# A change to a kernel

A Trainium2 kernel in raw Bass. Each change is traced through the code before it is run; then its result is given, and at the end why.

## The inputs

From the reference program:

~~~python
kernel_name = 'mk_hybrid_d4_jaxref_r8_c849c6'
~~~

The reference program's inputs, by name, type and shape:

~~~text
L0_attn_a_x: float32 [2, 1024, 128]
L0_attn_a_Wq: float32 [128, 128]
L0_attn_a_bq: float32 [128]
L0_attn_a_Wk: float32 [128, 128]
L0_attn_a_bk: float32 [128]
L0_attn_a_Wv: float32 [128, 128]
L0_attn_a_bv: float32 [128]
L0_attn_a_Wo: float32 [128, 128]
L0_attn_a_bo: float32 [128]
L0_attn_b_Wq: float32 [128, 128]
L0_attn_b_Wk: float32 [128, 32]
L0_attn_b_Wv: float32 [128, 32]
L0_attn_b_Wo: float32 [128, 128]
L0_ffn_w1: float32 [128, 512]
L0_ffn_b1: float32 [512]
L0_ffn_w2: float32 [512, 128]
L0_ffn_b2: float32 [128]
L1_attn_a_ln1_w: float32 [128]
L1_attn_a_ln1_b: float32 [128]
L1_attn_a_conv_w: float32 [128, 1, 4]
L1_attn_a_conv_b: float32 [128]
L1_attn_a_qk_w: float32 [128, 128]
L1_attn_a_v_w: float32 [128, 128]
L1_attn_a_g_w: float32 [128, 128]
L1_attn_a_g_b: float32 [128]
L1_attn_a_o_w: float32 [128, 128]
L1_attn_a_onorm_w: float32 [128]
L1_attn_a_onorm_b: float32 [128]
L1_attn_a_gamma_attn: float32 [16, 1, 1]
L1_attn_a_ln2_w: float32 [128]
L1_attn_a_ln2_b: float32 [128]
L1_attn_a_gate_w: float32 [512, 128]
L1_attn_a_up_w: float32 [512, 128]
L1_attn_a_down_w: float32 [128, 512]
L1_attn_a_gamma1: float32 [128]
L1_attn_a_gamma2: float32 [128]
L1_attn_b_Wq: float32 [128, 128]
L1_attn_b_bq: float32 [128]
L1_attn_b_Wk: float32 [128, 128]
L1_attn_b_bk: float32 [128]
L1_attn_b_Wv: float32 [128, 128]
L1_attn_b_bv: float32 [128]
L1_attn_b_Wo: float32 [128, 128]
L1_attn_b_bo: float32 [128]
L1_ffn_wqkv: float32 [2, 128, 1536]
L1_ffn_q_scale: float32 [2, 64]
L1_ffn_k_scale: float32 [2, 64]
L1_ffn_wo: float32 [2, 512, 128]
L1_ffn_ln_g: float32 [2, 128]
L1_ffn_ln_b: float32 [2, 128]
L1_ffn_w1: float32 [2, 128, 682]
L1_ffn_b1: float32 [2, 682]
L1_ffn_w2: float32 [2, 341, 128]
L1_ffn_b2: float32 [2, 128]
L2_attn_a_Wq: float32 [128, 128]
L2_attn_a_bq: float32 [128]
L2_attn_a_Wk: float32 [128, 128]
L2_attn_a_bk: float32 [128]
L2_attn_a_Wv: float32 [128, 128]
L2_attn_a_bv: float32 [128]
L2_attn_a_Wo: float32 [128, 128]
L2_attn_a_bo: float32 [128]
L2_attn_b_ln_g: float32 [128]
L2_attn_b_ln_b: float32 [128]
L2_attn_b_sq_w: float32 [128, 128]
L2_attn_b_sq_b: float32 [128]
L2_attn_b_srw_w: float32 [128, 128]
L2_attn_b_srw_b: float32 [128]
L2_attn_b_res_scale: float32 [1]
L2_attn_b_in_proj_w: float32 [128, 512]
L2_attn_b_conv_w: float32 [256, 4]
L2_attn_b_conv_b: float32 [256]
L2_attn_b_x_proj_w: float32 [256, 40]
L2_attn_b_dt_w: float32 [8, 256]
L2_attn_b_dt_b: float32 [256]
L2_attn_b_A_log: float32 [256, 16]
L2_attn_b_D: float32 [256]
L2_attn_b_out_proj_w: float32 [256, 128]
L2_ffn_W_fc: float32 [512, 128]
L2_ffn_ln_w: float32 [512]
L2_ffn_ln_b: float32 [512]
L2_ffn_W_proj: float32 [128, 512]
L3_attn_a_Wq: float32 [8, 128, 128]
L3_attn_a_bq: float32 [8, 128]
L3_attn_a_Wk: float32 [8, 128, 128]
L3_attn_a_bk: float32 [8, 128]
L3_attn_a_Wv: float32 [8, 128, 128]
L3_attn_a_bv: float32 [8, 128]
L3_attn_a_Wo: float32 [8, 128, 128]
L3_attn_a_bo: float32 [8, 128]
L3_attn_a_g1: float32 [8, 128]
L3_attn_a_be1: float32 [8, 128]
L3_attn_a_g2: float32 [8, 128]
L3_attn_a_be2: float32 [8, 128]
L3_attn_a_W1: float32 [8, 128, 512]
L3_attn_a_c1: float32 [8, 512]
L3_attn_a_W2: float32 [8, 512, 128]
L3_attn_a_c2: float32 [8, 128]
L3_attn_a_gf: float32 [128]
L3_attn_a_bef: float32 [128]
L3_attn_b_theta_log: float32 [64]
L3_attn_b_nu_log: float32 [64]
L3_attn_b_gamma_log: float32 [64]
L3_attn_b_B_re: float32 [64, 128]
L3_attn_b_B_im: float32 [64, 128]
L3_attn_b_C_re: float32 [128, 64]
L3_attn_b_C_im: float32 [128, 64]
L3_attn_b_D: float32 [128]
L3_ffn_ln1_scale: float32 [128]
L3_ffn_ln1_shift: float32 [128]
L3_ffn_wq: float32 [128, 128]
L3_ffn_wk: float32 [128, 128]
L3_ffn_wv: float32 [128, 128]
L3_ffn_wo: float32 [128, 128]
L3_ffn_bo: float32 [128]
L3_ffn_ln2_scale: float32 [128]
L3_ffn_ln2_shift: float32 [128]
L3_ffn_gate_w: float32 [128, 8]
L3_ffn_w1: float32 [8, 128, 256]
L3_ffn_w2: float32 [8, 128, 256]
L3_ffn_w3: float32 [8, 256, 128]
~~~

## The kernel

This version passes the check below. Parts that the changes do not touch are left out, as marked.

~~~python
import numpy as np
import concourse.bass as bass
from concourse import mybir
from contextlib import ExitStack
F32 = mybir.dt.float32
BF16 = mybir.dt.bfloat16
I32 = mybir.dt.int32
ACT = mybir.ActivationFunctionType
ALU = mybir.AluOpType
AX = mybir.AxisListType
PLAN = ["L0a", "L0f", "L0b", "L0f", "L1a", "L1f0", "L1f1", "L1b", "L1f0", "L1f1", "L2a", "L2f", "L2m", "L2f",
        "L3a0", "L3a1", "L3a2", "L3a3", "L3a4", "L3a5", "L3a6", "L3a7", "L3f", "L3l", "L3f"]
# ... lines 13 to 18 left out
def const_arrays():
# ... lines 20 to 27 left out
    return [("C", eye - np.float32(1 / 128)), ("AVG", np.full((128, 128), 1 / 128, np.float32)),
            ("ONE", np.ones((128, 128), np.float32)), ("I", eye), ("BLK8", blk(8)), ("BLK8C", blkc(8)), ("BLK64C", blkc(64)),
# ... lines 30 to 35 left out
def half_arrays():
# ... lines 37 to 43 left out
    return [("I", np.eye(128)), ("LOWQ", np.where(k <= i, 0, NEG)), ("LOWK", np.where(i <= k, 0, NEG)),
# ... lines 45 to 183 left out
def places(plan):
    at, where = 0, {}
    for sec in ["CST"] + plan:
# ... lines 187 to 189 left out
        for n, c, _ in layout(sec, None):
# ... lines 191 to 204 left out
    def on(self, key):
        return (None, 0) if COUNTING[0] else self.at[key]
# ... lines 207 to 210 left out
class Flags:
    def __init__(self, nc, ctx):
        self.nc, self.ctx, self.all, self.lines, self.engine = nc, ctx, {}, {}, None
# ... lines 214 to 217 left out
    def line_of(self, name):
        called = name if name in LINES else name.split("_")[0] + "_" + self.engine
# ... lines 220 to 233 left out
    def wait_ge(self, sem, value):
        if self.seen.get(id(sem), 0) < value:
            self.seen[id(sem)] = value
            self.e.wait_ge(sem, value)
def deal(places, items):
    return {item: places[n % len(places)] for n, item in enumerate(items)}
def drain(steps):
    for _ in steps:
# ... lines 242 to 248 left out
    wide = lambda p: (min(512, 128 * (p[1] + 1) - p[3]) if causal else 512) + 90
# ... lines 250 to 305 left out
def program(nc, plan, wall, half, pad, xin, out):
    where, _ = places(plan)
    ctx = ExitStack()
    with ctx:
        def sb(name, n):
            return ctx.enter_context(nc.sbuf_tensor(name, [128, n], F32))
# ... lines 312 to 316 left out
        H16 = ctx.enter_context(nc.sbuf_tensor("H16", [128, 1320], BF16))
# ... lines 318 to 324 left out
        PS = ctx.enter_context(nc.psum_tensor("PS", [128, 4096], F32))
        F = Flags(nc, ctx)
# ... lines 327 to 330 left out
        free = {}
        order = {causal: attention_order(causal) for causal in (False, True)}
        units_of = {causal: attention_units(causal) for causal in (False, True)}
        def bank(k, n=512):
            return PS[:, 512 * k:512 * k + n]
# ... lines 336 to 342 left out
        H = {"I": H16[:, 0:128], "LOWQ": H16[:, 128:256], "LOWK": H16[:, 256:384], "BAND": H16[:, 384:512], "BAND0": H16[:, 512:640],
             "EXP8": H16[0:48, 640:768], "EXP64": H16[0:24, 768:1280], "J8": H16[0:24, 1280:1288], "J32": H16[0:96, 1288:1320]}
# ... lines 345 to 363 left out
        def ln_pe(e, w, k, src, ready, chunks, A, B, sq=(0, 1, 2, 3), gap=0):
            for c in chunks:
# ... lines 366 to 368 left out
                for i in range(4):
                    if len(chunks) == 4:
                        t = mm(e, bank(A[c])[:, ts_(i)], (src[:, ts_(4 * c + i)], C("C")))
                    else:
                        t = e.transpose(bank(A[c])[:, ts_(i)], src[:, ts_(4 * c + i)], C("I"))
                t.then_inc(*F.ln_turned.up((k, c)))
                free[A[c]] = F.ln_normal.on((k, c))
            for _ in range(2 + gap):
                yield
            for c in chunks:
                w.wait_ge(*F.ln_normal.on((k, c)))
                w.wait_ge(*free[B[c]])
                for i in range(4):
                    t = e.transpose(bank(B[c])[:, ts_(i)], slot_of(sq[c])[:, ts_(i)], C("I"))
# ... lines 383 to 389 left out
        def ln_act(e, w, k, dst, chunks, A, B, g=None, b=None, sq=(0, 1, 2, 3), gap=0):
# ... lines 391 to 394 left out
            for _ in range(2 + gap):
# ... lines 396 to 403 left out
        def ln_dve(e, w, k, chunks, A, sq=(0, 1, 2, 3), gap=0):
# ... lines 405 to 419 left out
            for c in chunks:
                sums, mean, _ = ln_stats(c)
# ... lines 422 to 430 left out
            for c in chunks:
                _, mean, rstd = ln_stats(c)
# ... lines 433 to 436 left out
            for _ in range(2 + gap):
                yield
        def ln_pool(e, w, k, chunks, gap=0):
            share = 1.0 / 128.0 if len(chunks) == 4 else 1.0
            for c in chunks:
                _, mean, rstd = ln_stats(c)
# ... lines 443 to 446 left out
            for _ in range(3 + gap):
# ... lines 448 to 458 left out
        def twin_pe(e, w, s):
# ... lines 460 to 465 left out
            for inner in (1, 0):
                for c in ALL:
# ... lines 468 to 470 left out
                    for i in range(4):
                        t = e.transpose(twin_bank(c, inner)[:, ts_(i)], twin_slot(c, inner)[:, ts_(i)], C("I"))
# ... lines 473 to 541 left out
        def turned(e, p, f, n=16):
            for i in range(4):
                t = mm(e, p[0:3 * n, ts_(i)], (thirds(f, n)[:, i, :], H["I"]))
# ... lines 545 to 588 left out
        def la_pe(e, w, k, n, ready, W, chunks, banks, own, ones, added):
            pairs, bs, at = la_places(k, chunks, banks)
            _, _, _, _, num, rows = la_slots(chunks, own)
# ... lines 592 to 639 left out
            for c in chunks:
                b = at["turn", c]
                w.wait_ge(*F.la_rows.on((k, c)))
                mm(e, bank(b), (H["EXP8"], turned_rows(slot_of(rows[c])))).then_inc(*F.la_wide.up((k, c)))
# ... lines 644 to 656 left out
        def la_act(e, w, k, W, chunks, banks, own):
# ... lines 658 to 687 left out
            for _ in range(4):
# ... lines 689 to 810 left out
        def narrow_dve(e, w, k, c, banks, add):
            for _ in range(4):
# ... lines 813 to 896 left out
        def attention_pe(e, w, s, V, vhead, causal, wo, added):
            units = units_of[causal]
            for kind, n, *args in order[causal]:
                if kind == "max":
# ... lines 901 to 914 left out
                    if diag:
                        for g in range(2):
                            e.matmul(bank(ring(n + g))[:, m - 128:m], H["I"], H["LOWQ"], start=False, stop=True).then_inc(
# ... lines 918 to 920 left out
                if kind == "rows":
# ... lines 922 to 925 left out
                    for q2 in range(2):
                        for r2 in range(2):
                            l = MBT[:, 512 * ((i // 2) % 2) + 256 * q2 + 128 * r2:512 * ((i // 2) % 2) + 256 * q2 + 128 * r2 + 67]
                            t = mm(e, p[0:67, 256 * r2 + 128 * q2:256 * r2 + 128 * q2 + 128], (l, H["I"]))
                    t.then_inc(*F.at_max_turned.up((s, k, i)))
                    free[ring(n)] = F.at_max_rows.on((s, k, i))
                if kind == "front":
# ... lines 933 to 936 left out
                    sv = PS[:, 512 * ks:512 * ks + 1024].rearrange("p (j t) -> p j t", j=2)
# ... lines 938 to 944 left out
                    if diag:
                        for g in range(2):
                            t = e.matmul(sv[:, g, off:off + 128], H["I"], H["LOWK"], start=False, stop=True)
# ... lines 948 to 968 left out
                if kind == "finish":
# ... lines 970 to 973 left out
                    for i in range(4):
                        t = e.transpose(bank(p)[:, ts_(i)], slot(qc)[:, ts_(i)], C("I"))
                    t.then_inc(*F.at_sums_turned.up((s, k, qc)))
                    free[p] = F.at_divided.on((s, k, qc))
                if kind == "turn":
# ... lines 979 to 981 left out
                    for i in range(4):
                        t = e.transpose(bank(p)[:, ts_(i)], ATT[:, 4 * c + i, :], C("I"))
# ... lines 984 to 991 left out
        def attention_act(e, w, s, scale, causal):
            units = units_of[causal]
            for kind, n, *args in order[causal]:
# ... lines 995 to 1000 left out
                if kind == "front":
# ... lines 1002 to 1005 left out
                    sv = PS[:, 512 * ks:512 * ks + 1024].rearrange("p (j t) -> p j t", j=2)
# ... lines 1007 to 1099 left out
        ROPE = [("wq", "wqs", "cq", "sq", QP), ("wk", "wks", "ck", "sk", KP)]
# ... lines 1101 to 1121 left out
        def l0b_dve(e, w, s, W):
            w.wait_ge(*x_ready(s - 1, 3))
            e.memset(V4, 1.0).then_inc(*F.v_ones.up(s))
            for j in range(9):
                if j < 8:
                    c, side = divmod(j, 2)
                    _, _, tc, tsn, _ = ROPE[side]
# ... lines 1129 to 1243 left out
        def l1a_pe(e, w, s, W):
# ... lines 1245 to 1269 left out
            for c in ALL:
                w.wait_ge(*F.conv_rows.on((s, c)))
                mm(e, bank(c), (H["EXP8"], turned_rows(slot(4 + c)))).then_inc(*F.conv_wide.up((s, c)))
# ... lines 1273 to 1308 left out
        def l1a_dve(e, w, s, W):
# ... lines 1310 to 1338 left out
            first = slice(0, 1024)
            w.wait_ge(*F.conv_gate.on((s, 1)))
            w.wait_ge(*F.conv_v_copied.on((s, 1)))
            e.tensor_tensor(s1[:, first], v[:, first], g[:, first], ALU.mult).then_inc(*F.dve_step.up())
            w.wait_ge(*F.dve_step.newest())
            e.tensor_tensor(s1[:, first], s1[:, first], dec, ALU.mult).then_inc(*F.conv_decayed.up((s, 0)))
# ... lines 1345 to 1383 left out
                    for b in range(2):
                        w.wait_ge(*F.conv_rdecay.on(s))
                        w.wait_ge(*F.conv_k_unit.on((s, 2 * b + 1)))
                        e.tensor_tensor(h[:, 1024 * b:1024 * b + 1024], rdec, KPAD[:, b, 1:1025], ALU.mult).then_inc(*F.conv_scaled.up((s, b)))
                drain(ln_pool(e, w, (s, k), ALL))
            for c in ALL:
                w.wait_ge(*F.conv_x2.on((s, c)))
                e.tensor_tensor(X[:, cs(c)], X[:, cs(c)], x1[:, cs(c)], ALU.add).then_inc(*x_done[c].up(s))
        QH = big(2, 2).rearrange("p (r z t) -> p r z t", r=4, z=2)
        KH = big(4, 2).rearrange("p (r z t) -> p r z t", r=4, z=2)
        VH = big(6, 2).rearrange("p (t n) -> p t n", t=8)
        KB = big(8)[:, 0:256].rearrange("p (r t) -> p r t", r=4)
        VX = VXT[:, :].rearrange("p (t n) -> p t n", t=4)
        GH = [AR[:, 17152 + 512 * m:17664 + 512 * m] for m in range(3)]
        PW = [AR[:, 18688 + 256 * i:18944 + 256 * i].rearrange("p (g t) -> p g t", g=2) for i in range(4)]
        PTR = [AR[:, 19712 + 256 * i:19968 + 256 * i].rearrange("p (g t) -> p g t", g=2) for i in range(3)]
        PARTS = [AR[:, 22528 + 512 * i:23040 + 512 * i] for i in range(2)]
        OB = AR[:, 23552:25600].rearrange("p (r t) -> p r t", r=4)
        RN = SM[:, 128:256]
        NM = [SM[:, 8 + 8 * i:14 + 8 * i] for i in range(8)]
        PROJ = [("q", "sq", "sqs", "tqc", "tqs", QH), ("k", "sk", "sks", "tkc", "tks", KH)]
        ITEMS = [(r, z) for z in (1, 0) for r in range(4)]
        SLOTS = range(-16, 142)
        UNITS = 128
        def ln_slot(q):
            return 16 * q + 30 if q < 7 else 134
        def gate_slot(q):
            return 16 * q + 39 if q < 6 else (133, 138)[q - 6]
        def down_slot(q):
            return gate_slot(q) + (2 if q == 6 else 1)
        def l1f_dense(slot_):
            g, n = slot_ // 16 + 1, slot_ % 16
            first, second = [], []
            if 3 <= g and slot_ - 3 in [ln_slot(q) for q in range(8)]:
                first += [("back", q, 0) for q in range(8) if ln_slot(q) + 3 == slot_]
            if g < 8:
                for j, at in enumerate((0, 1, 2, 3, 5, 6, 9, 10)):
                    if n == at:
                        first += [("a", g, j)]
                second = [("norm", g, j) for j, at in enumerate((2, 3, 4, 4, 6, 7, 10, 11)) if n == at] + second
                if n == 11:
                    first += [("turn", g, 0)]
                wide = 12 if g else 13
                if n in (wide, wide + 1):
                    first += [("wide", g, 2 * (n - wide))]
                    second += [("wide", g, 2 * (n - wide) + 1)]
                second += [("v", g, j) for j, at in enumerate((8, 11, 14, 15) if g else (8, 11, 12, 12)) if n == at]
            for q in range(8):
                if slot_ == 16 * q + 20:
                    first += [("wo", q, 0)]
                if slot_ == ln_slot(q):
                    second += [("ln", q, 0)]
                if slot_ == gate_slot(q):
                    first += [("gate", q, 0), ("up", q, 0), ("gate", q, 1)]
                    second += [("up", q, 1), ("gate", q, 2), ("up", q, 2)]
                if slot_ == down_slot(q):
                    first += [("down", q, 0)]
            return first, second
        def l1f_banks():
            items = [x for u in SLOTS for part in l1f_dense(u) for x in part if x[0] not in ("norm", "ln", "back")]
            return deal((5, 6, 7), items)
        def unit(u):
            g, n = u // 16, u % 16
            return g, n // 4, n % 4
        def shift_act(e, w, k, src, ready, c):
            w.wait_ge(*ready)
            copy(e, big(1)[0:64, cs(c)], src[0:64, cs(c)]).then_inc(*F.half_copied.up(k))
        def shift_dve(e, w, k, src, ready, c):
            h, first = big(1), 512 * c + (1 if c % 2 == 0 else 0)
            w.wait_ge(*ready)
            if c % 2 == 0:
                e.memset(h[64:128, 512 * c:512 * c + 1], 0.0)
            e.tensor_copy(h[64:128, first:512 * c + 512], src[64:128, first - 1:512 * c + 511]).then_inc(*F.half_shifted.up(k))
        def score_at(u):
            return bank(u % 2, 256).rearrange("p (g t) -> p g t", g=2)
        TURNED = bank(2, 256).rearrange("p (g t) -> p g t", g=2)
        def l1f_weights(s):
            views = [weights(s), weights(s + 1)]
            return lambda g: views[g // 4]
        def l1f_pe(e, w, s, W0):
# ... lines 1464 to 1469 stand in the diff
                    c, Wg = g % 4, W(g)
                    if x in at:
                        k = at[x]
                        if name == "a" and j == 0:
                            w.wait_ge(*F.half_copied.on((s, 0, g)))
                            w.wait_ge(*F.half_shifted.on((s, 0, g)))
                        if name == "turn":
                            w.wait_ge(*F.head_parts.on((s, g)))
                        if name == "wide":
                            w.wait_ge(*F.head_rows.on((s, g)))
                        if name == "wo":
                            w.wait_ge(*F.win_o.on((s, g, 3)))
                        if name == "gate":
# ... lines 1483 to 1488 stand in the diff
                        mm(e, bank(k), (Wg(PROJ[z][0])[:, ts_(r)], h[:, cs(c)])).then_inc(*F.head_mm.up((s, g, j)))
                        free[k] = F.head_cos.on((s, g, j))
                    if name == "norm":
                        r, z = ITEMS[j]
                        w.wait_ge(*F.head_squared.on((s, g, j)))
                        if j % 4 == 0:
                            w.wait_ge(*free[4])
                        for i in range(4):
                            n = 32 * z + 8 * i + 2 * r
                            t = mm(e, bank(4)[:, n:n + 2], (slot(j % 4)[:, ts_(i)], C("BLK64C")))
                        t.then_inc(*F.head_norm.up((s, g, j)))
                        free[4] = F.head_norm_max.on((s, g, z))
                    if name == "v":
                        mm(e, bank(k), (h[:, ts_(4 * c + j)], Wg("v"))).then_inc(*F.head_v.up((s, g, j)))
                        free[k] = F.head_v_copied.on((s, g, j))
                    if name == "turn":
                        turned(e, bank(k), PARTS[g % 2], 8).then_inc(*F.head_turned.up((s, g)))
                        free[k] = F.head_rows.on((s, g))
                    if name == "wide":
                        mm(e, bank(k), (H["EXP64"][:, ts_(j)], turned_rows(PARTS[g % 2], 8))).then_inc(*F.head_wide.up((s, g, j)))
                        free[k] = F.head_k.on((s, g, j))
                    if name == "wo":
                        mm(e, bank(k), *[(Wg("wo")[:, ts_(r)], OB[:, r, :]) for r in range(4)]).then_inc(*F.win_wo.up((s, g)))
                        free[k] = F.win_x1.on((s, g))
                    if name == "ln":
                        next(norm[g])
                    if name == "back":
                        drain(norm[g])
                    if name == "gate":
                        mm(e, bank(k), (Wg("w1")[:, 384 + 128 * j:512 + 128 * j], h[:, cs(c)])).then_inc(*F.geglu_gate.up((s, g, j)))
                        free[k] = F.geglu_bent.on((s, g, j))
                    if name == "up":
                        mm(e, bank(k), (Wg("w1")[:, ts_(j)], h[:, cs(c)])).then_inc(*F.geglu_up.up((s, g, j)))
                        free[k] = F.geglu_h.on((s, g, j))
                    if name == "down":
                        mm(e, bank(k), *[(Wg("w2")[:, ts_(m)], GH[m]) for m in range(3)]).then_inc(*F.geglu_down.up((s, g)))
                        free[k] = F.geglu_x.on((s + g // 4, c))
            def scores(u, g):
                c, r, i = unit(u)
                z, sv, top, P = c % 2, score_at(u), c % 2 == 0 and i == 0, slice(64 * g, 64 * g + 64)
                q, k = QH[P, r, z, ts_(i)], KH[P, r, z, :]
                if g == 0:
                    e.matmul(bank(u % 2, 256), H["I"], H["BAND0" if top else "BAND"].unsqueeze(1).to_broadcast([128, 2, 128]), start=True, stop=False)
                e.matmul(sv[0:64, g, 0:64], q[:, 0:64], k[:, 128 * i:128 * i + 64], start=False, stop=(g == 1 and top))
                if not top:
                    e.matmul(sv[0:64, g, 64:128], q[:, 0:64], k[:, 128 * i - 64:128 * i] if i else KB[P, r, :], start=False, stop=(g == 1))
                return e.matmul(sv[64:128, g, :], q[:, 64:128], k[:, ts_(i)], start=False, stop=(g == 1))
            def values(u):
                c, r, i = unit(u)
                tb, tile, rows = PTR[u % 3], 4 * (c % 2) + i, slice(0, 64 if c % 2 == 0 and i == 0 else 128)
                for g in range(2):
                    d, o = slice(128 * r + 64 * g, 128 * r + 64 * g + 64), bank(3)[64 * g:64 * g + 64, ts_(i)]
                    e.matmul(o[:, 64:128], VH[:, tile, d], tb[:, g, 64:128], start=True, stop=True)
                    t = e.matmul(o[:, 0:64], VX[rows, i, d], tb[rows, g, 0:64], start=True, stop=True)
                return t
            def fill(n):
                w.wait_ge(*free[0])
                for _ in range(n):
                    e.matmul(bank(0), H["I"], H16[:, 0:512], start=True, stop=True)
            for u in SLOTS:
                first, second = l1f_dense(u)
                if u == 48:
                    begin(w, s + 1)
                if 0 <= u < UNITS:
                    g, r, i = unit(u)
                    if i == 0 and r == 0:
                        w.wait_ge(*F.head_k.on((s, g, 3)))
                        w.wait_ge(*F.head_sum.on((s, g, 7)))
                    if i == 0 and g % 2:
                        w.wait_ge(*F.head_tail.on((s, g)))
                    w.wait_ge(*(free[u] if u < 2 else F.win_exp.on((s, u - 2))))
                    scores(u, 0).then_inc(*F.win_score_one.up((s, u)))
                if 0 <= u - 4 < UNITS:
                    g, r, i = unit(u - 4)
                    w.wait_ge(*F.win_pt.on((s, u - 4)))
                    if i == 0:
                        w.wait_ge(*F.head_v_copied.on((s, g, 3)))
                        w.wait_ge(*free[3])
                    w.wait_ge(*F.win_vx.on((s, g, i)))
                    values(u - 4).then_inc(*F.win_pv.up((s, u - 4)))
                if 0 <= u < UNITS:
                    w.wait_ge(*F.win_score_one.on((s, u)))
                    scores(u, 1).then_inc(*F.win_score.up((s, u)))
                if 0 <= u - 4 < UNITS:
                    g, r, i = unit(u - 4)
                    if i == 3:
                        free[3] = F.win_o.on((s, g, r))
# ... lines 1576 to 1583 stand in the diff
                if u == -2:
                    fill(12)
                dense(second)
                if u == -1:
                    fill(8)
            free[0], free[1] = F.win_exp.on((s, UNITS - 2)), F.win_exp.on((s, UNITS - 1))
            free[2] = F.win_pt.on((s, UNITS - 1))
        def l1f_act(e, w, s, W0):
            h, x1, at, W = big(1), big(10), l1f_banks(), l1f_weights(s)
            norm = {q: ln_act(e, w, (s, q), h, [q % 4], {q % 4: 4}, {q % 4: 4}, W(q)("lg"), W(q)("lb"), {q % 4: 12 + (q + 1) % 2}) for q in range(8)}
            for c in ALL:
                shift_act(e, w, (s, 0, c), big(0), F.ln_out.on((s, c)), c)
            for u in SLOTS:
                first, second = l1f_dense(u)
                if u == 48:
                    begin(w, s + 1)
                if 0 <= u < UNITS:
                    g, r, i = unit(u)
                    nm, pw, sv = NM[u % 8], PW[u % 4], score_at(u)
                    rq = RN[:, 64 * (g % 2) + 8 * i + 2 * r:64 * (g % 2) + 8 * i + 2 * r + 2]
                    w.wait_ge(*F.win_bias.on((s, u)))
                    if u >= 4:
                        w.wait_ge(*F.win_turned.on((s, u - 4)))
                    for z in range(2):
                        t = e.activation(pw[:, z, :], sv[:, z, :], ACT.Exp, bias=nm[:, 2 + z:3 + z], scale=rq[:, z:z + 1], accum_out=nm[:, 4 + z:5 + z])
                    t.then_inc(*F.win_exp.up((s, u)))
                if 0 <= u - 4 < UNITS and u % 4 == 3:
                    g, r, i = unit(u - 4)
                    w.wait_ge(*F.win_pv.on((s, u - 4)))
                    if r == 0 and g:
                        w.wait_ge(*F.win_wo.on((s, g - 1)))
                    copy(e, OB[:, r, :], bank(3)).then_inc(*F.win_o.up((s, g, r)))
                for x in first + second:
                    name, g, j = x
                    if name == "a":
                        if 8 * g + j >= 4:
                            w.wait_ge(*F.head_norm.on((s, g, j - 4) if j >= 4 else (s, g - 1, j + 4)))
                        w.wait_ge(*F.head_mm.on((s, g, j)))
                        if 8 * g + j >= 2:
                            w.wait_ge(*swap_in[(j - 2) % 4].on((s, g, j - 2) if j >= 2 else (s, g - 1, j + 6)))
                        copy(e, RAW[j % 2], bank(at[x])).then_inc(*F.head_raw.up((s, g, j)))
                        e.activation(slot(j % 4), bank(at[x]), ACT.Square).then_inc(*F.head_squared.up((s, g, j)))
                    if name == "v":
                        w.wait_ge(*F.head_v.on((s, g, j)))
                        if g >= 2 and j == 3:
                            w.wait_ge(*F.win_vx.on((s, g - 1, 0)))
                        copy(e, VH[:, 4 * (g % 2) + j, :], bank(at[x])).then_inc(*F.head_v_copied.up((s, g, j)))
                    if name == "turn":
                        w.wait_ge(*F.head_turned.on((s, g)))
                        copy(e, turned_rows(PARTS[g % 2], 8), bank(at[x])[0:24, :]).then_inc(*F.head_rows.up((s, g)))
                    if name == "back":
                        drain(norm[g])
                    if name == "gate":
                        w.wait_ge(*F.geglu_gate.on((s, g, j)))
                        if g:
                            w.wait_ge(*F.geglu_down.on((s, g - 1)))
                        e.activation(GH[j], bank(at[x]), ACT.Gelu, bias=W(g)("b1")[:, 3 + j:4 + j]).then_inc(*F.geglu_bent.up((s, g, j)))
                for q in range(8):
                    if u == 16 * q + 21:
                        shift_act(e, w, (s, 1, q), x1, F.win_x1.on((s, q)), q % 4)
                    if u == down_slot(q) + 1 and q < 4:
                        shift_act(e, w, (s, 0, q + 4), big(0), F.geglu_x.on((s, q)), q)
        def l1f_dve(e, w, s, W0):
            x, h, x1, at, W = big(0), big(1), big(10), l1f_banks(), l1f_weights(s)
            norm = {q: ln_dve(e, w, (s, q), [q % 4], {q % 4: 4}, {q % 4: 12 + (q + 1) % 2}) for q in range(8)}
            roots = {}
            for c in ALL:
                shift_dve(e, w, (s, 0, c), x, F.ln_out.on((s, c)), c)
            def gated(items):
                for name, g, j in items:
                    if name == "up":
                        w.wait_ge(*F.geglu_up.on((s, g, j)))
                        w.wait_ge(*F.geglu_bent.on((s, g, j)))
                        stt(e, GH[j], bank(at[name, g, j]), W(g)("b1")[:, j:j + 1], GH[j], ALU.add, ALU.mult).then_inc(*F.geglu_h.up((s, g, j)))
            for u in SLOTS:
                if u == 48:
                    begin(w, s + 1)
                if 0 <= u < UNITS:
                    g, r, i = unit(u)
                    nm, rq = NM[u % 8], RN[:, 64 * (g % 2) + 8 * i + 2 * r:64 * (g % 2) + 8 * i + 2 * r + 2]
# ... lines 1664 to 1672 left out
                first, second = l1f_dense(u - 1) if u > -16 else ([], [])
                for item in first + second:
                    name, g, j = item
                    c = g % 4
                    if name == "a":
                        r, z = ITEMS[j]
                        _, scale, _, table, _, dst = PROJ[z]
# ... lines 1680 to 1706 left out
                for name, g, j in l1f_dense(u - 2)[0] if u > -15 else []:
                    if name == "a":
                        _, _, scale, _, table, _ = PROJ[ITEMS[j][1]]
                        w.wait_ge(*swap_in[j % 4].on((s, g, j)))
                        stt(e, slot(4 + j % 4), slot(4 + j % 4), W(g)(scale), W(g)(table)[:, cs(g % 2)], ALU.mult, ALU.mult).then_inc(*F.head_sin.up((s, g, j)))
                first, second = l1f_dense(u)
                gated(first)
                if 0 <= u - 2 < UNITS:
# ... lines 1715 to 1717 left out
                    e.tensor_copy(PTR[(u - 2) % 3], TURNED).then_inc(*F.win_pt.up((s, u - 2)))
# ... lines 1719 to 1739 left out
        def l1f_pool(e, w, s, W0):
            for u in SLOTS:
# ... lines 1742 to 1745 left out
                first, second = l1f_dense(u - 1) if u > -16 else ([], [])
# ... lines 1747 to 1784 left out
        def l2a_pe(e, w, s, W):
# ... lines 1786 to 1799 left out
            for u in range(len(ROWS) + 2):
                if u < len(ROWS):
                    b, i = ROWS[u]
                    ks, wide = 2 * (u % 2), 128 * (i + 1)
                    sc = PS[:, 512 * ks:512 * ks + 1024]
# ... lines 1805 to 1810 left out
                    e.matmul(sc[:, wide - 128:wide], H["I"], H["LOWQ"], start=False, stop=True).then_inc(*F.one_score.up((s, u)))
                    free[ks] = free[ks + 1] = F.one_exp.on((s, u))
                if 1 <= u <= len(ROWS):
# ... lines 1814 to 1817 left out
                    for z in range(i + 1):
                        t = e.transpose(PS[:, 2048 + 128 * z:2176 + 128 * z], PROB[(u - 1) % 3][:, ts_(z)], C("I"))
# ... lines 1820 to 1829 left out
        def l2a_act(e, w, s, W):
# ... lines 1831 to 1839 left out
            for u in range(len(ROWS) + 2):
                if u < len(ROWS):
# ... lines 1842 to 1846 left out
                    e.activation(PROB[u % 3][:, 0:wide], PS[:, 512 * ks:512 * ks + wide], ACT.Exp, bias=SM[:, 60 + u:61 + u], scale=sc,
                                 accum_out=SM[:, 80 + u:81 + u]).then_inc(*F.one_exp.up((s, u)))
                if 1 <= u <= len(ROWS):
# ... lines 1850 to 1853 left out
                    copy(e, PROBT[(u - 1) % 2][:, 0:wide], PS[:, 2048:2048 + wide]).then_inc(*F.one_pt.up((s, u - 1)))
# ... lines 1855 to 1858 left out
        def l2a_dve(e, w, s, W):
            sc = float(np.float32(128.0) ** np.float32(-0.5))
            for u, (b, i) in enumerate(ROWS):
# ... lines 1862 to 1864 left out
                e.tensor_reduce(nm, PS[:, 512 * ks:512 * ks + wide], AX.X, ALU.max, negate=True).then_inc(*F.dve_step.up())
# ... lines 1866 to 1888 left out
        def l2f_pe(e, w, s, W):
# ... lines 1890 to 1896 left out
            for c, step in l2f_skew():
# ... lines 1898 to 1919 left out
                if step == 3:
                    w.wait_ge(*F.wide_rstd.on((s, c)))
                    w.wait_ge(*free[k])
                    for i in range(4):
                        t = mm(e, bank(k)[:, ts_(i)], (SV[:, 16 + 4 * c + i:17 + 4 * c + i].to_broadcast([128, 128]), C("I")))
# ... lines 1925 to 2012 left out
        DA = PS[:, 2048:3072]
# ... lines 2014 to 2016 left out
        PB_, PC_ = PS[:, 0:1024], PS[:, 1024:2048]
        MY = PS[:, 3072:4096]
        STEPS = [(b, d, j) for b in range(2) for d in range(2) for j in range(16)]
        def l2m_pe(e, w, s, W):
# ... lines 2021 to 2054 left out
            for k in range(-2, len(STEPS) + 1):
                if 0 <= k < len(STEPS):
# ... lines 2057 to 2059 left out
                    for o in range(2):
                        t = mm(e, PC_[:, cs(o)], (H["J32"][:, 16 + j:17 + j].to_broadcast([96, 128]), BC[0:96, 1024 * b + 512 * o:1024 * b + 512 * o + 512]))
                    t.then_inc(*F.ssm_c.up((s, k)))
                    free[2] = free[3] = F.ssm_hc.on((s, k))
                if k + 2 < len(STEPS):
# ... lines 2065 to 2067 left out
                    for o in range(2):
                        t = mm(e, PB_[:, cs(o)], (H["J32"][:, j:j + 1].to_broadcast([96, 128]), BC[0:96, 1024 * b + 512 * o:1024 * b + 512 * o + 512]))
                    t.then_inc(*F.ssm_b.up((s, k + 2)))
                    free[0] = free[1] = F.ssm_b_copied.on((s, k + 2))
                if k >= 1:
# ... lines 2073 to 2077 left out
                    for o in range(2):
                        t = e.matmul(MY[:, cs(o)], C("I"), DB[(k - 1) % 4][:, cs(o)], start=(j == 0), stop=(j == 15))
# ... lines 2080 to 2292 left out
        def layers_pool(e, w, s0, c):
            yield from ln_pool(e, w, (s0, "in"), [c])
            for l in range(8):
                for _ in range(9):
                    yield
                yield from ln_pool(e, w, (s0 + l, "a"), [c], 2)
                for _ in range(5):
# ... lines 2300 to 2336 left out
        def l3f_pe(e, w, s, W):
# ... lines 2338 to 2346 left out
            for kind, *at in MOE_STEPS:
# ... lines 2348 to 2360 left out
                if kind == "turn":
                    c = at[0]
                    w.wait_ge(*F.moe_weight_parts.on(s))
                    for i in range(4):
                        t = mm(e, bank(k)[0:24, ts_(i)], (WP[:, 4 * c + i, :], H["I"]))
                    t.then_inc(*F.moe_weight_turned.up((s, c)))
                    free[k] = F.moe_weight_rows.on((s, c))
                if kind == "weight":
# ... lines 2369 to 2371 left out
                    mm(e, bank(k), (H["J8"][:, x:x + 1].to_broadcast([24, 128]), WT[0:24, cs(c)])).then_inc(*F.moe_weight.up((s, u)))
# ... lines 2373 to 2562 left out
        def load(e, s):
            b0, nb, _ = where[plan[s]]
# ... lines 2565 to 2571 left out
        def sp_main(e):
            w, F.engine = Waits(e), "sp"
            b0, nb, _ = where["CST"]
            e.dma_start(CS[:, :], wall[:, b0:b0 + nb]).then_inc(*F.consts_in.up("full", 16))
            e.dma_start(H16[:, :], half[:, :]).then_inc(*F.consts_in.up("half", 16))
# ... lines 2577 to 2656 left out
        def _(e):
            sp_main(e)
        @block.tensor
        def _(e):
            pe_main(e)
        @block.scalar
        def _(e):
            act_main(e)
        @block.vector
        def _(e):
            dve_main(e)
        @block.gpsimd
        def _(e):
            pool_main(e)
def kernel(**inputs):
# ... lines 2672 to 2676 left out
    for sec, (begin, _, names) in where.items():
# ... lines 2678 to 2682 left out
    half = np.concatenate([a for _, a in consts], 1).astype(ml_dtypes.bfloat16)
# ... lines 2684 to 2694 left out
~~~

## The check

Each version is built for the chip and then run in the instruction-level simulator with its race detector on. The run must end, and the outputs must be finite and agree with the reference within bounds. A version can fail by a data race, a semaphore race, a deadlock, NaN or inf, wrong values, a read of memory that it has not written, or a refusal by the build. The simulator fills memory that was never written with NaN and refuses most reads of bytes that still belong to an earlier tile. The race detector takes semaphore waits and drains, with what follows from them, as order. Queue order serves between TensorE's matmuls and transposes, except in the row-tile case below; on another engine it does not order a compute instruction's write after an earlier compute instruction's read, whatever the distance. It also counts as data races, when nothing orders them, two engines on one PSUM bank and 32-partition quadrant, reads included; two matmuls from different row tiles of one tiling mode into one bank and quadrant; and two Pool instructions in which different Q7 cores both read or both write the same 16 partitions, the cores being counted from each operand's start partition. A wait on an engine's compute instruction covers its earlier compute instructions. Most reads of SBUF or PSUM bytes last written under another tensor's name are refused, padding included.

## Change 1, to the kernel above

~~~diff
--- before.py
+++ after.py
@@ -1464,6 +1464,9 @@
             h, at, W = big(1), l1f_banks(), l1f_weights(s)
             shifted = lambda q: lambda c: [F.half_copied.on((s, 1, q)), F.half_shifted.on((s, 1, q))]
             norm = {q: ln_pe(e, w, (s, q), h, shifted(q), [q % 4], {q % 4: 4}, {q % 4: 4}, {q % 4: 12 + (q + 1) % 2}) for q in range(8)}
+            def keep(k, n):
+                for _ in range(n):
+                    e.matmul(PS[:, 512 * k + 256:512 * k + 512], H["I"], H16[:, 0:256], start=True, stop=True)
             def dense(items):
                 for x in items:
                     name, g, j = x
@@ -1483,6 +1486,8 @@
                             w.wait_ge(*F.ln_out.on(((s, g), c)))
                         if name == "down":
                             w.wait_ge(*F.geglu_h.on((s, g, 2)))
+                        if name == "wide" and j == 3:
+                            keep(3, 8)
                         w.wait_ge(*free[k])
                     if name == "a":
                         r, z = ITEMS[j]
@@ -1576,8 +1581,10 @@
                 dense(first)
                 if 0 <= u - 2 < UNITS:
                     pw = PW[(u - 2) % 4]
+                    w.wait_ge(*(F.win_pt.on((s, u - 3)) if u >= 3 else free[2]))
+                    if (u < 112 and not first) or u >= 124:
+                        keep(2, 4)
                     w.wait_ge(*F.win_p.on((s, u - 2)))
-                    w.wait_ge(*(F.win_pt.on((s, u - 3)) if u >= 3 else free[2]))
                     for g in range(2):
                         t = e.transpose(TURNED[:, g, :], pw[:, g, :], C("I"))
                     t.then_inc(*F.win_turned.up((s, u - 2)))
~~~

### Trace

1. Hunks, in order.
 - Hunk 1 defines `keep(k, n)`: n matmuls, stationary `H["I"]`, moving `H16[:, 0:256]`, into columns 256:512 of PSUM bank k, with start and stop set. It has no semaphore.
 - Hunk 2 calls `keep(3, 8)` in `dense` for `("wide", g, 3)`, ahead of `w.wait_ge(*free[k])`. It touches bank 3.
 - Hunk 3 moves the `win_pt`/`free[2]` wait ahead of the `win_p` wait and puts `keep(2, 4)` between them in some slots. It touches bank 2.

2. Operands. `H16` is [128, 1320] bf16, so both operands are bf16 over 128 partitions. The output is 256 fp32 columns, 1 KiB, inside one 2 KiB bank. `fill` already streams `H16[:, 0:512]` against `H["I"]`, so nothing new is read. The product is never read, so its value does not matter.

3. Does `keep(2, 4)` overwrite live data? `TURNED = bank(2, 256)` covers columns 0:256, and `keep` covers 256:512. The Trainium skill's PSUM page says that a `first_mm` matmul clears bits over the whole bank but not data, so bytes in 0:256 stay. The following transposes into `TURNED` rewrite those columns.

4. Does `keep(2, 4)` collide with DVE on bank 2? DVE reads it in `e.tensor_copy(PTR[(u - 2) % 3], TURNED)`, counted by `win_pt`.
 - u = 2: the wait is `free[2]`, the last reader from before.
 - u = 3: the wait is `win_pt (s, 0)`, the read of the transposes issued in slot 2.
 - u = 50: it is `win_pt (s, 47)`, for the transposes of slot 49.
 - u = 129: it is `win_pt (s, 126)`, for slot 128.
 The wait stands before `keep` in every case. The next DVE read waits on `win_turned`, attached to the last transpose, which follows `keep`; matmuls complete in program order. The moved wait is what closes this.

5. Can the swapped waits deadlock? PE needed both before the same transposes. Between them stand only four matmuls that wait on nothing, and no increment moved across either wait. The set of things PE awaits before its next increment is unchanged. No cycle is added.

6. `keep(3, 8)` in steady state. For g >= 1, `wide = 12`, so j = 3 falls at n = 13. `("wide", g, 3)` is in `second`, so it is issued late in the slot.
 - u = 13: `values(9)` has been issued, with i = 1 and r = 2. Bank 3 holds columns 0:128 from u = 12 and 128:256 from u = 13. `keep` writes 256:512, where i = 2 and i = 3 go in slots 14 and 15.
 - u = 61 and the last, u = 109 (g = 7), have u - 4 = 57 and 105, again i = 1.
 Later `values` use `start=True, stop=True`, so they overwrite rather than add.

7. ACT on bank 3. It reads by `copy(e, OB[:, r, :], bank(3))` at u % 4 == 3. Before slot 13, the preceding `values` with i = 0 (u = 12) waited on `free[3]`, set to `win_o` of r = 1. The next read waits on `win_pv (s, 11)`, issued in slot 15, after `keep`. No overlap remains.

8. Row tiles. `keep` uses all 128 rows. `values` uses 128 rows, or rows 0:64 only at i = 0, whose columns 0:128 `keep` does not touch. No second row tile of the same mode enters banks 2 or 3; the `scores` row halves stay in banks 0 and 1.

9. The exception is g = 0: `wide = 13`, so j = 3 falls at u = -2. In `l1f_pe`, PE first waits on `free[3]` at u = 4. Is bank 3 still being read by the preceding section? Before `keep`, PE waits on `head_rows (s, 0)`. ACT issues that copy after four `shift_act` calls, which wait on `ln_out (s, c)` for c = 0..3. DVE likewise runs four `shift_dve` calls on `ln_out` before its head work. The norm's PSUM readers precede its outputs, so waiting on all four puts PE after that norm and the residual work feeding it. The exact setter of `free[3]` at entry is in left-out lines; a reader outside this chain cannot be excluded there, but the printed lines show none.

10. Second call (after L1b): the same entry chain with its own `s`. On leaving, `free[2]` is the last `win_pt` and `free[3]` the last `win_o`; both DVE and ACT reads follow the last `keep` into those banks.

11. Weighing. The additions are filler matmuls in the unused half of bank 2 and in columns 256:512 of bank 3, which `values` overwrites later. The riskiest access is `keep(3, 8)` at u = -2, ordered by `w.wait_ge(*F.head_rows.on((s, g)))` through the `ln_out` waits. In the steady state the `free[3]` wait at i = 0 and the moved `win_pt` wait close the collisions. The forecast is a pass, with a bank 3 race at entry as the remaining doubt.

Verdict before the run: it passes the check (chance of passing: 83 in 100).

### Result

The version passed the check.

## Why change 1 passed

A near version failed with a data race:

~~~text
PsumBankConflict: PSUM bank conflict (core 0): PE WRITE(PS) and the earlier DVE READ(PS) both use PSUM bank 2, partitions 0-31, and nothing orders them: the earlier instruction is DVE instruction #925 and engine PE is only synchronized with DVE instructions through #917.
Prior Instruction I-33270 : DVE TensorCopy wait:S[win_pe]>=10 out=[dt.float32@AR_set+19968:[[25600, 128], [1, 256]]] in=[dt.float32@PS_set+1024:[[4096, 128], [1, 256]]]  update:S[win_dve]++1
[cut]
~~~

From that version to this one:

~~~diff
--- before.py
+++ after.py
@@ -1465,7 +1465,7 @@
             shifted = lambda q: lambda c: [F.half_copied.on((s, 1, q)), F.half_shifted.on((s, 1, q))]
             norm = {q: ln_pe(e, w, (s, q), h, shifted(q), [q % 4], {q % 4: 4}, {q % 4: 4}, {q % 4: 12 + (q + 1) % 2}) for q in range(8)}
-            def keep(n):
+            def keep(k, n):
                 for _ in range(n):
-                    e.matmul(PS[:, 1280:1536], H["I"], H16[:, 0:256], start=True, stop=True)
+                    e.matmul(PS[:, 512 * k + 256:512 * k + 512], H["I"], H16[:, 0:256], start=True, stop=True)
             def dense(items):
                 for x in items:
@@ -1488,5 +1488,5 @@
                             w.wait_ge(*F.geglu_h.on((s, g, 2)))
                         if name == "wide" and j == 3:
-                            keep(8)
+                            keep(3, 8)
                         w.wait_ge(*free[k])
                     if name == "a":
@@ -1580,10 +1580,10 @@
                         free[3] = F.win_o.on((s, g, r))
                 dense(first)
-                if (0 <= u < 112 and not first) or 124 <= u < 128:
-                    keep(4)
                 if 0 <= u - 2 < UNITS:
                     pw = PW[(u - 2) % 4]
+                    w.wait_ge(*(F.win_pt.on((s, u - 3)) if u >= 3 else free[2]))
+                    if (u < 112 and not first) or u >= 124:
+                        keep(2, 4)
                     w.wait_ge(*F.win_p.on((s, u - 2)))
-                    w.wait_ge(*(F.win_pt.on((s, u - 3)) if u >= 3 else free[2]))
                     for g in range(2):
                         t = e.transpose(TURNED[:, g, :], pw[:, g, :], C("I"))
~~~

The easiest place to break was bank 2. Every `e.tensor_copy(PTR[(u - 2) % 3], TURNED)` on DVE reads it, and `keep(2, 4)` writes its other half. Disjoint columns do not help: the check, like the Trainium skill's PSUM page, goes by bank and 32-partition quadrant. What keeps it right is the `win_pt (s, u - 3)` wait, now ahead of `keep`.

The near version called `keep(4)` on bank 2 before that wait. Its first such slot is u = 4, where `first` is empty. By then PE has waited only for `win_pt (s, 0)`, so the copy of item 1 may still be reading. The message fits: output `AR_set+19968` is `PTR[1]`. `win_pe>=10` also fits, if `win_pe` is shared by the `win_` names: PE's increments over u = 0 to 3 number 2 + 2 + 3 + 3, the tenth being slot 3's `win_turned`. The printed part of the message does not name the PE instruction, so slot 4 is likely rather than stated.

The near version's `keep(8)` ran after the slot's transposes (u = 13, for example), with that copy unawaited. It now goes to bank 3, where the `free[3]` wait at i = 0 has covered ACT's last read and the next read waits for slot 15's `win_pv`. That second conflict alone was not run.

The trace in hindsight. The forecast was right. Step 4 decided it: the moved `win_pt` wait covers the previous slot's `TURNED` read before `keep(2, 4)` writes. Recounted, its pairs hold (u = 3 with item 0, u = 50 with 47, u = 129 with 126), as do step 6's items 9, 57 and 105, all i = 1.



Step 4's claim that the DVE read waits on `win_turned` rested on left-out lines; the near version's message, with `wait:S[win_pe]>=10` on that copy, supports it. Step 9's chain for bank 3 at u = -2 rested on left-out lines about the earlier section's readers. The pass settles that doubt for the checker only; the chip was not run.

To carry over. When filler matmuls are put into the unused half of a PSUM bank, check that TensorE has already waited for the other engine's latest read of that bank and quadrant, because different columns do not prevent the conflict.
